# A change to a kernel

A Trainium2 kernel in raw Bass. Each change is traced through the code before it is run; then its result is given, and at the end why.

## The inputs

From the reference program:

~~~python
kernel_name = 'mk_cond_resid_d4_seqx_r8_10d49c'
~~~

The reference program's inputs, by name, type and shape:

~~~text
x: float32 [128, 32, 128]
cond_8: float32 [128, 8]
L0_cond_skill_gate: float32 [8, 128, 512]
L0_cond_skill_up: float32 [8, 128, 512]
L0_cond_skill_down: float32 [8, 512, 128]
L0_cond_shared_gate: float32 [128, 512]
L0_cond_shared_up: float32 [128, 512]
L0_cond_shared_down: float32 [512, 128]
L1_cond_W_base: float32 [128, 128]
L1_cond_b_base: float32 [128]
L1_cond_As: float32 [8, 16, 128]
L1_cond_Bs: float32 [8, 128, 16]
L2_cond_weight: float32 [8, 128, 128]
L2_cond_mask: float32 [128, 128]
L2_cond_bias: float32 [128]
L3_cond_W_up: float32 [8, 256, 128]
L3_cond_b_up: float32 [8, 256]
L3_cond_W_gate: float32 [8, 256, 128]
L3_cond_b_gate: float32 [8, 256]
L3_cond_W_down: float32 [8, 128, 256]
L3_cond_b_down: float32 [8, 128]
~~~

## The kernel

This version passes the check below. Parts that the changes do not touch are left out, as marked.

~~~python
from contextlib import ExitStack
import numpy as np
import concourse.bass as bass
from concourse import mybir
ALU = mybir.AluOpType
ACT = mybir.ActivationFunctionType
AX_X = mybir.AxisListType.X
F32 = mybir.dt.float32
F32R = mybir.dt.float32r
BF16 = mybir.dt.bfloat16
# ... lines 11 to 17 stand in the diff
TOPK, LAYERS = 2, 12
TB = P // S
TB_SHIFT = TB.bit_length() - 1
T0 = (B * TOPK + E * (TB - 1)) // TB
T3 = (B + E * (TB - 1)) // TB
N0, N3 = T0 * TB, T3 * TB
G = 16
NG = B // G
W0 = 3 * I0
W3 = 3 * I3
B3 = 2 * I3 + F
ZC = 4
SC = S // ZC
# ... lines 31 to 45 stand in the diff
    return n + 1
def constants():
    c = np.zeros((P, C_END), np.float32)
    p = np.arange(P)
# ... lines 50 to 56 stand in the diff
    c[:, C_ZC:C_ZC + ZC] = np.arange(ZC)
    for row in range(KY):
        for half in (0, 64):
            c[half + row, C_Y + Y_PART[row // E]] = 1
    return c
def build(nc, consts_d, cond_d, xt_d, w0_d, w1_d, cond_er_d, b1_d, w2_d, mask_d, condt_d, b2_d, w3_d, b3_d, out_d):
    z_d = nc.dram_tensor("layer0_slots", (N0 * S, F), F32, kind="Internal").ap()
    w2_split = nc.dram_tensor("layer2_weight_parts", (3, E, P, F), BF16, kind="Internal").ap()
    b3_split = nc.dram_tensor("layer3_bias_split", (2, P, E * B3 // P), F32, kind="Internal").ap()
    with ExitStack() as ctx:
        def sb(name, shape, dt=F32):
            return ctx.enter_context(nc.sbuf_tensor(name, shape, dt))
        def sem(name):
            return ctx.enter_context(nc.semaphore(name))
        SIZE_A, SIZE_B, SIZE_C, SIZE_D, SIZE_W = 98304, 32768, 16384, 24576, 24576
        SIZE_ALL = SIZE_A + SIZE_B + SIZE_C + SIZE_D + SIZE_W
        sb("arena", [P, SIZE_ALL // 4])
        A = nc.sbuf_base - SIZE_ALL
        RB = A + SIZE_A
        RC = RB + SIZE_B
        RD = RC + SIZE_C
        RW = RD + SIZE_D
        def at(name, offset, shape, dt=F32):
            return nc.alloc_sbuf_tensor_at(name, shape, dt, offset=offset)
# ... lines 81 to 83 left out
        res = at("residual", RC, [P, B, S])
# ... lines 85 to 87 left out
        h = at("hidden", RW + 4096, [P, 2, 512])
        hh = at("hidden_hi", RW + 8192, [P, 2, 512], F32R)
        hl = at("hidden_lo", RW + 12288, [P, 2, 512], F32R)
# ... lines 91 to 101 stand in the diff
        mask = at("mask", RD + 12288, [P, F])
        w1raw = at("w1_raw", RD + 12800, [P, 3 * F])
        er_raw = at("cond_er_raw", RD + 14336, [P, B])
        yraw = at("cond_t_raw", RD + 14848, [P, B])
        yp = at("cond_t_parts", RD + 15360, [P, 3, B], BF16)
        ysum = at("cond_t_sum", RD + 16128, [P, B])
# ... lines 108 to 136 stand in the diff
        rt = sb("route_scratch", [P, 24, E])
        oh = sb("onehots", [P, 2, E])
        pair = sb("pairs_bf16", [P, 2 * E], BF16)
# ... lines 140 to 144 left out
        pos = sb("pos", [P, 3])
        idx = sb("gather_rows", [P, ZC, 2], I32)
        rw = sb("rw", [P, 2])
# ... lines 148 to 158 stand in the diff
        yres = sb("tile_rest", [P, 2, F])
        b1 = sb("b1", [P, 1])
        b2 = sb("b2", [P, 1])
# ... lines 162 to 171 stand in the diff
        stage_free = sem("stage_free")
        ld_late = sem("ld_late")
        ld_g = [sem(f"ld_gather{i}") for i in range(ZC)]
        ld_w3 = [sem(f"ld_w3{i}") for i in range(2)]
        route = sem("route_step")
# ... lines 177 to 182 left out
        slots_done = sem("slots_done")
        tables = sem("tables_done")
        consts_done = sem("consts_done")
        x_hi = sem("x_hi")
        x_lo = sem("x_lo")
# ... lines 188 to 191 left out
        sh_gate, sh_up, sh_gelu, sh_mul, sh_hi, sh_lo, sh_down, sh_out = (
            sem("sh_" + n) for n in ("gate", "up", "gelu", "mul", "hi", "lo", "down", "out"))
        (m_xs, m_gate, m_up, m_gelu, m_mul, m_turn, m_hi, m_lo, m_down, m_rest, m_out) = (
            sem("moe_" + n) for n in ("xs", "gate", "up", "gelu", "mul", "turn", "hi", "lo", "down", "rest", "out"))
        z_done = sem("z_stored")
        z_free = sem("z_free")
# ... lines 198 to 219 stand in the diff
            sp.dma_start(b2[:, :], b2_d).then_inc(ld_c, 16)
            nb = B // LOADC
# ... lines 222 to 246 left out
            for k in range(3):
                sp.dma_start(w2_split[k].rearrange("g o t -> o g t"), w2p[:, k, :, :]).then_inc(w2_split_done, 16)
            sp.wait_ge(w2_split_done, 48)
            sp.wait_ge(m_down, finished(T0 - 1))
            for half in range(2):
# ... lines 252 to 294 stand in the diff
                pool.tensor_tensor(xt[:, g * G:(g + 1) * G, 1, :], xraw[:, g * G:(g + 1) * G, :],
                                   xt[:, g * G:(g + 1) * G, 0, :].bitcast(F32), ALU.subtract).then_inc(x_lo, 1)
# ... lines 297 to 307 left out
            def bring(dst, src, table, i, used, ready):
                _, rows = nc.values_load_multi_w_load_instructions(
                    table[0:1, bass.ds(2 * TB * i, 2 * TB)], engines=POOL, min_val=0, max_val=B - 1,
                    skip_runtime_bounds_check_because="the table holds batches")
                for half in range(2):
                    pool.wait_ge(used, reusable(2 * i + half))
                    for q in range(TB):
                        last = pool.tensor_copy(dst[:, half, :, q, :],
                                                src[:, bass.ds(rows[TB * half + q], 1), :, :].rearrange("p a k s -> p (a k) s"))
                    last.then_inc(ready, 1)
# ... lines 318 to 325 left out
            for g in range(-2, NG):
                if g + 2 < NG:
                    n = g + 2
                    pool.wait_ge(l_x1h, n + 1)
                    pool.tensor_tensor(x1l[:, n % 3, :], x1[:, n % 3, :], x1h[:, n % 3, :].bitcast(F32), ALU.subtract).then_inc(l_x1l, 1)
                if 0 <= g + 1 < NG:
# ... lines 332 to 350 stand in the diff
            act.activation(sc[:, 7:8], kc[:, 0:1], ACT.Gelu_apprx_tanh)
            for g in range(NG):
                if g == 2:
                    act.wait_ge(ld_w[0], 16)
                    act.copy(ws[:, 0, :], stage[:, 0, :]).then_inc(ws_hi, 1)
# ... lines 356 to 365 left out
            def expert_hi(e, buf, count):
                act.wait_ge(ld_w[buf], 16 * count)
                act.copy(wx[:, bass.ds(e, 1), 0, :].rearrange("p a n -> p (a n)"), stage[:, buf, :]).then_inc(wx_hi, 1)
            def sh_act(g, last, e, buf, count):
                for c in range(4):
                    if not (last and c == 3):
                        sh_gelu_chunk(4 * g + c + 1, (c + 1) % 4)
                    sh_hi_chunk(4 * g + c, c)
# ... lines 374 to 385 stand in the diff
                act.activation(gt[:, par, :], bank(2 * par), ACT.Gelu_apprx_tanh).then_inc(m_gelu, 1)
            def hi(t, par):
                act.wait_ge(m_turn, finished(t))
                act.wait_ge(m_down, reusable(t))
                act.copy(hh[:, par, :], bank(4 + par)).then_inc(m_hi, 1)
            def rest(t, par):
# ... lines 392 to 412 left out
            for g in range(-3, NG - 1):
# ... lines 414 to 421 left out
                if 0 <= g + 1 < NG:
                    n = g + 1
                    act.wait_ge(l_hs, n + 1)
                    if n >= 2:
# ... lines 426 to 441 stand in the diff
                act.activation(st[:, par, :], bank(par, I3), ACT.Silu).then_inc(e_silu, 1)
            def hi3(t, par):
# ... lines 444 to 465 stand in the diff
                dve.sem_inc(s, CREDIT)
            steps = [0]
            def step(ins):
                steps[0] += 1
                ins.then_inc(route, 1)
                dve.wait_ge(route, steps[0])
# ... lines 472 to 475 left out
            dve.tensor_scalar(sc[:, 1:2], sc[:, 0:1], -1.0, None, ALU.mult).then_inc(max_done, 1)
            dve.tensor_copy(ident_r[:, 0:P], ident).then_inc(consts_done, 1)
# ... lines 478 to 484 stand in the diff
            step(dve.tensor_scalar(oh[:, 0, :], desc, sc[:, 2:3], None, ALU.is_equal))
            step(dve.scalar_tensor_tensor(out=rt[:, 3, :], in0=oh[:, 0, :], scalar=-3.0e38, in1=cond[:, :],
# ... lines 487 to 520 left out
            def route_slots():
                step(dve.tensor_tensor(prod[:, 0, :], rt[:, 10, :], oh[:, 0, :], ALU.mult))
# ... lines 523 to 528 stand in the diff
                dve.tensor_scalar(sel3[:, :], iota[:, 0:N3], pos[:, 2:3], None, ALU.is_equal).then_inc(sel_done, 1)
                dve.tensor_scalar(before3[:, :], iota[:, 0:N3], pos[:, 2:3], None, ALU.is_gt).then_inc(sel_done, 1)
            def route_experts():
                t4 = kc[0:1, C_T4:C_T4 + 72]
                for l, (n, table) in enumerate(((72, expert0), (40, expert3))):
                    step(dve.tensor_tensor(cmp_t[0:1, :, 0:n], t4[:, None, 0:n].to_broadcast([1, E, n]),
                                           end[0:1, l, :].unsqueeze(2).to_broadcast([1, E, n]), ALU.is_ge))
# ... lines 536 to 549 stand in the diff
            def sh_mul_chunk(n, c):
                dve.wait_ge(sh_up, n + 1)
                dve.wait_ge(sh_gelu, finished(n))
                dve.wait_ge(sh_lo, reusable(n))
# ... lines 554 to 650 left out
            for g in range(-3, NG):
# ... lines 652 to 660 left out
                if 0 <= g + 1 < NG:
                    n = g + 1
                    dve.wait_ge(l_a, n + 1)
                    if n >= 1:
                        dve.wait_ge(l_hsl, n)
                    dve.tensor_tensor(grp(hs[:, :]), grp(bank(2 + n % 2)), er[:, None, :].to_broadcast([P, 4, B]), ALU.mult).then_inc(l_hs, 1)
                if g >= 0:
# ... lines 668 to 686 stand in the diff
                dve.tensor_tensor(h3[:, par, :], st[:, par, :], ps[:, par, I3:2 * I3], ALU.mult).then_inc(e_mul, 1)
# ... lines 688 to 710 stand in the diff
                pe.sem_inc(s, CREDIT)
            def split_product(out, w, m, start=True, stop=True):
                for n, (a, b) in enumerate(((0, 0), (0, 1), (1, 0))):
                    last = pe.matmul(out, w[a], m[b], start=start and n == 0, stop=stop and n == 2)
                return last
# ... lines 716 to 743 left out
            sh_in(0, 1, 1)
            with pe.Fori(0, NG // 2 - 1) as i:
# ... lines 746 to 755 stand in the diff
                _, e = nc.values_load_multi_w_load_instructions(
                    table[0:1, bass.ds(start, count)], engines=PE, min_val=0, max_val=E - 1,
                    skip_runtime_bounds_check_because="the table holds experts")
                return e
            def both_products(out, x, w, e, inner, start, last_stop):
                halves = out.rearrange("p (k n) -> p k n", k=2)
                for c in range(inner // P):
                    down = w[:, bass.ds(e, 1), :, 2 * inner + c * P:2 * inner + (c + 1) * P].rearrange("p a k n -> p (a k) n")
                    for n, v in enumerate(x):
                        last = pe.matmul(halves, v[:, c * P:(c + 1) * P], down, start=start and c == 0 and n == 0,
                                         stop=last_stop and c == inner // P - 1 and n == 1, skip_group_check=True)
                return last
            def weights(w, e, k, a, b):
                return w[:, bass.ds(e, 1), k, a:b].rearrange("p a n -> p (a n)")
# ... lines 770 to 806 left out
            for g in range(-2, NG):
                if g + 2 < NG:
# ... lines 809 to 812 left out
                    for s in range(4):
                        col = (4 * (n % 2) + s) * F
                        last = pe.transpose(bank(n % 2)[:, s * P:(s + 1) * P], gath[:, n // 2, 0, col:col + F], ident)
                    last.then_inc(l_turn, 1)
                if 0 <= g + 1 < NG:
# ... lines 818 to 821 left out
                    split_product(bank(2 + n % 2), A_, (x1h[:, n % 3, :], x1l[:, n % 3, :])).then_inc(l_a, 1)
                if g >= 0:
                    if g >= 2:
                        pe.wait_ge(l_x2, g - 1)
# ... lines 826 to 863 stand in the diff
                pe.wait_ge(e_lo, reusable(t))
# ... lines 865 to 895 stand in the diff
    from concourse import mybir as _mybir
    from concourse.bass_utils import run_bass_kernel_spmd as _run
# ... lines 898 to 903 left out
    w3 = _np.stack([mlp(u.T, g.T, d.T, I3) for u, g, d in zip(v["L3_cond_W_up"], v["L3_cond_W_gate"], v["L3_cond_W_down"])])
    w1 = _np.concatenate([v["L1_cond_As"].reshape(P, F).T, v["L1_cond_W_base"].T,
                          v["L1_cond_Bs"].transpose(0, 2, 1).reshape(P, F)], axis=1)
    rows = _np.zeros((2, 64, B), cond.dtype)
    rows[:, 0:KY] = _np.tile(cond.T, (KY // E, 1))
    arrays = {
# ... lines 910 to 916 left out
        "w_layer2": v["L2_cond_weight"].transpose(1, 0, 2),
        "mask": v["L2_cond_mask"],
# ... lines 919 to 925 stand in the diff
    args = [nc.dram_tensor(k, a.shape, _mybir.dt.from_np(a.dtype), kind="ExternalInput").ap() for k, a in arrays.items()]
    args.append(nc.dram_tensor("out", (N3, S, F), _mybir.dt.float32, kind="ExternalOutput").ap())
# ... lines 928 to 930 left out
~~~

## The check

Each version is built for the chip and then run in the instruction-level simulator with its race detector on. The run must end, and the outputs must be finite and agree with the reference within bounds. A version can fail by a data race, a semaphore race, a deadlock, NaN or inf, wrong values, a read of memory that it has not written, or a refusal by the build. The simulator fills memory that was never written with NaN and refuses most reads of bytes that still belong to an earlier tile.

## Change 1, to the kernel above

~~~diff
--- before.py
+++ after.py
@@ -11,7 +11,7 @@
 I32 = mybir.dt.int32
 POOL = (mybir.EngineType.Pool,)
 PE = (mybir.EngineType.PE,)
-SP = (mybir.EngineType.SP,)
+DVE = (mybir.EngineType.DVE,)
 P = 128
 B, S, F = 128, 32, 128
 E, I0, I3, R = 8, 512, 256, 16
@@ -31,15 +31,21 @@
 LOADC = 4
 CREDIT = 2
 C_ID, C_U, C_ONE, C_B = 0, 128, 256, 384
-C_DESC = 385
+C_DESC = 512
 C_IOTA = C_DESC + E
 C_T4 = C_IOTA + N0
 C_ZC = C_T4 + 72
 C_Y = C_ZC + ZC
-C_END = C_Y + 3
+C_Q = C_Y + 3
+C_S = C_Q + TB
+C_END = C_S + 1
 W_PART = (0, 0, 1, 1, 0, 2)
 Y_PART = (0, 1, 0, 1, 2, 0)
 KY = E * len(W_PART)
+HB = B // 2
+OB = 512 // HB
+U = 8
+NU = B // U
 def finished(n):
     return n + 1 + CREDIT
 def reusable(n):
@@ -50,7 +56,9 @@
     c[:, C_ID:C_ID + P] = np.eye(P)
     c[:, C_U:C_U + P] = p[:, None] < p[None, :]
     c[:, C_ONE:C_ONE + P] = 1
-    c[:, C_B] = p
+    c[:, C_B:C_B + P] = p[:, None]
+    c[:, C_Q:C_Q + TB] = p[:, None] // S == np.arange(TB)
+    c[:, C_S] = p % S
     c[:, C_DESC:C_DESC + E] = E - np.arange(E)
     c[:, C_IOTA:C_IOTA + N0] = np.arange(N0)
     c[:, C_T4:C_T4 + 72] = TB * np.arange(72)
@@ -91,11 +99,16 @@
         xs = at("tile_x", RW + 16384, [P, 2, 2, TB, S], F32R)
         ysb = at("tile_out", RW + 18432, [P, 2, 2, F])
         cmp_t = at("tile_compare", RW + 20480, [P, E, 72])
+        tmp3 = at("slot_tmp3", RW + 16384, [P, 2, N3])
         sel0 = at("slot_onehot0", RW + 22784, [P, N0], BF16)
         sel3 = at("slot_onehot3", RW + 23360, [P, N3], BF16)
         before3 = at("slot_before3", RW + 23680, [P, N3], BF16)
-        wstk = at("w2_stack", A + 49152, [64 + KY, F // 2, F], BF16)
-        wbot = at("w_bot", A + 65536, [P, B, F])
+        hs = at("adapter_h", A, [P, 512])
+        x1 = at("x1", A + 2048, [P, 3, 512])
+        x1h = at("x1_hi", A + 8192, [P, 3, 512], F32R)
+        x1l = at("x1_lo", A + 14336, [P, 3, 512], F32R)
+        hsh = at("adapter_hi", A + 20480, [P, 2, 512], F32R)
+        hsl = at("adapter_lo", A + 24576, [P, 2, 512], F32R)
         gath = at("gathered", RB, [P, ZC, TOPK, SC * F])
         w2raw = at("w2_raw", RD, [P, E, F])
         w2p = at("w2_parts", RD + 4096, [P, 3, E, F], BF16)
@@ -108,29 +121,27 @@
         b3raw = at("b3_raw", RD + 16896, [P, E * B3 // P])
         b3h = at("b3_hi", RD + 17408, [P, E * B3 // P], F32R)
         b3l = at("b3_lo", RD + 17920, [P, E * B3 // P], F32R)
-        x1 = at("x1", RW, [P, 3, 512])
-        x1h = at("x1_hi", RW + 6144, [P, 3, 512], F32R)
-        x1l = at("x1_lo", RW + 12288, [P, 3, 512], F32R)
-        hsh = at("adapter_hi", RW + 18432, [P, 2, 512], F32R)
-        hsl = at("adapter_lo", RD + 18432, [P, 2, 512], F32R)
-        w3raw = at("w3_raw", RW + 18432, [P, 2, W3])
-        hs = at("adapter_h", A, [P, 512])
+        wbot = [at(f"w_bot{i}", A + 65536 * i, [P, HB, 2, F], F32R) for i in range(2)]
+        x3s = at("x3_slots", RD, [P, N3 + TB, S])
+        rest2 = at("layer2_rest", RD + 20480, [P, 2, U, S])
+        wstk = at("w2_stack", RW, [64 + KY, F // 2, F], BF16)
+        x2hl = at("x2_hi_lo", RW + 16384, [P, 2, G, 2, S], F32R)
         w3 = at("w3_hi_lo", A, [P, E, 2, W3], F32R)
-        x3t = at("x3_hi_lo", A + 49152, [P, B, 2, S], F32R)
-        b3 = at("b3_rows", RD, [2, E, B3], F32R)
-        st = at("silu_out", RW, [P, 2, I3])
-        h3 = at("hidden3", RW + 2048, [P, 2, I3])
-        h3h = at("hidden3_hi", RW + 4096, [P, 2, I3], F32R)
-        h3l = at("hidden3_lo", RW + 6144, [P, 2, I3], F32R)
-        xs3 = at("tile_x3", RW + 8192, [P, 2, 2, TB, S], F32R)
-        osb = at("tile_out3", RW + 10240, [P, 2, 2, F])
-        yres3 = at("tile_rest3", RW + 12288, [P, 2, F])
+        b3 = at("b3_up_gate", A + 49152, [2, E, 2 * I3], F32R)
+        b3d = at("b3_down", RW + 6144, [2, E, F], F32R)
+        w3raw = at("w3_raw", RW, [P, 2, W3])
+        RH = A + 65536
+        st = at("silu_out", RH, [P, 2, I3])
+        h3 = at("hidden3", RH + 2048, [P, 2, I3])
+        h3h = at("hidden3_hi", RH + 4096, [P, 2, I3], F32R)
+        h3l = at("hidden3_lo", RH + 6144, [P, 2, I3], F32R)
+        xs3 = at("tile_x3", RH + 8192, [P, 4, 2, P], F32R)
+        osb = at("tile_out3", RH + 12288, [P, 4, F])
+        yres3 = at("tile_rest3", RH + 14336, [P, 2, F])
         kc = sb("constants", [P, C_END])
-        kb = sb("constants_bf16", [P, 257], BF16)
+        kb = sb("constants_bf16", [P, 4 * P], BF16)
         ident = kc[:, C_ID:C_ID + P]
-        before = kb[:, 0:P]
-        ones = kb[:, P:2 * P]
-        batch = kb[:, 2 * P:2 * P + 1]
+        ident_b, before, ones, batch = (kb[:, n * P:(n + 1) * P] for n in range(4))
         ident_r = sb("identity_zero_identity", [P, 3 * P], F32R)
         ones_r = sb("ones_r", [2, P], F32R)
         cond = sb("cond", [P, E])
@@ -148,11 +159,12 @@
         wt = sb("top_weights", [P, 2])
         sc = sb("scalars", [P, 8])
         batch0 = sb("slot_batch0", [1, N0], I32)
-        batch3 = sb("slot_batch3", [1, N3], I32)
+        slot3 = sb("batch_slot3", [1, B], I32)
+        pos3 = sb("slot3_bf16", [P, 1], BF16)
         expert0 = sb("tile_expert0", [1, 72], I32)
         expert3 = sb("tile_expert3", [1, 40], I32)
-        row3 = sb("slot_row3", [1, N3], I32)
-        tmp3 = sb("slot_tmp3", [1, 2, N3])
+        row3 = sb("out_rows3", [P, T3], I32)
+        row_now = sb("out_row_of_store", [P, 4], I32)
         w1 = sb("w1_hi_lo", [P, 2, 3 * F], F32R)
         er = sb("cond_er", [P, B])
         ystk = sb("cond_stack", [P, B], BF16)
@@ -162,10 +174,12 @@
         ps = ctx.enter_context(nc.psum_tensor("ps", [P, 8, 512], F32))
         def bank(n, width=512):
             return ps[:, n, 0:width]
-        def dbank(n, start=0, end=F):
-            return ps[:, bass.ds(n, 1), start:end].rearrange("p a n -> p (a n)")
         def gen_out(n):
-            return F // 2 * (n % 2) + 4 * (n // 2)
+            return F // 2 * (n % 2) + OB * (n % 16 // 2)
+        def gen_bank(n):
+            return 2 * (n // 2 % 3) + n % 2
+        def gen_slot(n, k):
+            return wbot[n // 16][:, :, k, gen_out(n):gen_out(n) + OB].rearrange("p b o -> p o b")
         ld_c = sem("ld_constants")
         ld_x = [sem(f"ld_x{i}") for i in range(LOADC)]
         ld_w = [sem(f"ld_stage{i}") for i in range(2)]
@@ -198,22 +212,23 @@
         w2_parts, w2_split_done, w2_stack = (sem("w2_" + n) for n in ("parts", "split", "stack"))
         w1_hi, w1_lo = sem("w1_hi"), sem("w1_lo")
         y_stk, er_done = sem("y_stack"), sem("er_done")
-        gen_mm, gen_act, gen_dve = sem("gen_mm"), sem("gen_act"), sem("gen_dve")
+        gen_mm, gen_hi, gen_lo = sem("gen_mm"), sem("gen_hi"), sem("gen_lo")
+        x2_hi, x2_lo = sem("x2_hi"), sem("x2_lo")
+        x3_clear = sem("x3_slots_cleared")
         mix1, mix2, wt_done = sem("mix1"), sem("mix2"), sem("wt_done")
         (l_turn, l_x1, l_x1h, l_x1l, l_a, l_hs, l_hsh, l_hsl, l_o, l_x2) = (
             sem("l1_" + n) for n in ("turn", "x1", "x1h", "x1l", "a", "hs", "hsh", "hsl", "o", "x2"))
         b3_hi, b3_lo, b3_rows = sem("b3_hi"), sem("b3_lo"), sem("b3_rows")
         w3_hi, w3_lo = sem("w3_hi"), sem("w3_lo")
-        q_mm, q_x3, q_hi, q_lo = (sem("l2_" + n) for n in ("mm", "x3", "hi", "lo"))
-        (e_xs, e_in, e_silu, e_mul, e_turn, e_hi, e_lo, e_down, e_rest, e_out) = (
-            sem("l3_" + n) for n in ("xs", "in", "silu", "mul", "turn", "hi", "lo", "down", "rest", "out"))
-        out_pair = [sem(f"out_pair{i}") for i in range(2)]
-        out_free = sem("out_free")
+        q_mm, q_rest, q_sum, q_x3 = (sem("l2_" + n) for n in ("mm", "rest", "sum", "x3"))
+        (e_xhi, e_xlo, e_in, e_silu, e_mul, e_turn, e_hi, e_lo, e_down, e_rest, e_out) = (
+            sem("l3_" + n) for n in ("x_hi", "x_lo", "in", "silu", "mul", "turn", "hi", "lo", "down", "rest", "out"))
+        row_set = sem("out_row_set")
+        stored = [sem(f"out_stored{i}") for i in range(4)]
         block = ctx.enter_context(nc.Block())
         @block.sync
         def _(sp):
             sp.sem_inc(z_free, CREDIT)
-            sp.sem_inc(out_free, CREDIT)
             sp.dma_start(kc[:, :], consts_d).then_inc(ld_c, 16)
             sp.dma_start(cond[:, :], cond_d).then_inc(ld_c, 16)
             sp.dma_start(b1[:, :], b1_d).then_inc(ld_c, 16)
@@ -252,43 +267,30 @@
                 for n, k in enumerate(W_PART):
                     row = 64 * half + E * n
                     sp.dma_start(wstk[row:row + E, :, :], w2_split[k, :, 64 * half:64 * half + 64]).then_inc(w2_stack, 16)
-            sp.wait_ge(l_o, NG)
+            sp.wait_ge(b3_lo, 1)
+            sp.wait_ge(b3_hi, 1)
+            sp.dma_start(b3_split[0], b3h[:, :].bitcast(F32)).then_inc(b3_rows, 16)
+            sp.dma_start(b3_split[1], b3l[:, :].bitcast(F32)).then_inc(b3_rows, 16)
+            sp.wait_ge(b3_rows, 32)
+            sp.wait_ge(gen_mm, 32)
             for e in range(E):
                 if e >= 2:
                     sp.wait_ge(w3_lo, e - 1)
                 sp.dma_start(w3raw[:, e % 2, :], w3_d[e]).then_inc(ld_w3[e % 2], 16)
-            sp.wait_ge(b3_lo, 1)
-            sp.wait_ge(b3_hi, 1)
-            sp.wait_ge(y_stk, 1)
-            sp.wait_ge(w1_lo, 1)
-            sp.wait_ge(er_done, 1)
-            sp.dma_start(b3_split[0], b3h[:, :].bitcast(F32)).then_inc(b3_rows, 16)
-            sp.dma_start(b3_split[1], b3l[:, :].bitcast(F32)).then_inc(b3_rows, 16)
-            sp.wait_ge(b3_rows, 32)
-            sp.dma_start(b3[:, :, :].rearrange("p a b -> p (a b)").bitcast(F32),
-                         b3_split.rearrange("k p n -> k (p n)")).then_inc(b3_rows, 16)
-            def store(i, parity, count):
-                sp.wait_ge(e_out, finished(2 * i + 1))
-                _, rows = nc.values_load_multi_w_load_instructions(
-                    row3[0:1, bass.ds(2 * TB * i, 2 * TB)], engines=SP, min_val=0, max_val=N3 - 1,
-                    skip_runtime_bounds_check_because="the table holds a permutation of the rows")
-                for half in range(2):
-                    for q in range(TB):
-                        sp.dma_start(out_d[bass.ds(rows[TB * half + q], 1)].rearrange("a s f -> (a s) f"),
-                                     osb[q * S:(q + 1) * S, parity, half, :]).then_inc(out_pair[parity], 16)
-            per = 16 * 2 * TB
-            with sp.Fori(0, T3 // 4) as i:
-                for parity in range(2):
-                    store(2 * i + parity, parity, i)
-                    sp.wait_ge(out_pair[parity], per * (i + 1))
-                    sp.sem_inc(out_free, 1)
-            for n in range(T3 // 4 * 2, T3 // 2):
-                store(n, n % 2, n // 2)
-                sp.wait_ge(out_pair[n % 2], per * (n // 2 + 1))
+                if e == 1:
+                    rows = b3_split.rearrange("k p n -> k (p n)")
+                    up_gate = E * 2 * I3
+                    sp.dma_start(b3d[:, :, :].rearrange("p a b -> p (a b)").bitcast(F32), rows[:, up_gate:]).then_inc(b3_rows, 16)
+                    sp.wait_ge(q_mm, NU // 2)
+                    sp.dma_start(b3[:, :, :].rearrange("p a b -> p (a b)").bitcast(F32), rows[:, :up_gate]).then_inc(b3_rows, 16)
+            for k in range(4):
+                sp.wait_ge(stored[k], 16 * (1 + (T3 - k + 3) // 4))
         @block.gpsimd
         def _(pool):
             pool.sem_inc(m_up, CREDIT)
-            pool.sem_inc(stage_free, 1)
+            pool.sem_inc(stage_free, CREDIT)
+            for k in range(4):
+                pool.sem_inc(stored[k], 16)
             for g in range(2, NG):
                 pool.wait_ge(x_hi, g + 1)
                 pool.wait_ge(x_lo, g)
@@ -332,19 +334,46 @@
                     n = g + 1
                     pool.wait_ge(l_hsh, n + 1)
                     pool.tensor_tensor(hsl[:, n % 2, :], hs[:, :], hsh[:, n % 2, :].bitcast(F32), ALU.subtract).then_inc(l_hsl, 1)
-            for n in range(NG):
-                pool.wait_ge(q_hi, n + 1)
-                pool.tensor_tensor(x3t[:, n * G:(n + 1) * G, 1, :], x1[:, n % 2, :].rearrange("p (b s) -> p b s", s=S),
-                                   x3t[:, n * G:(n + 1) * G, 0, :].bitcast(F32), ALU.subtract).then_inc(q_lo, 1)
-                pool.wait_ge(w3_hi, n + 1)
-                pool.tensor_tensor(w3[:, n, 1, :], w3raw[:, n % 2, :], w3[:, n, 0, :].bitcast(F32), ALU.subtract).then_inc(w3_lo, 1)
-            pool.sem_inc(e_in, CREDIT)
-            pool.wait_ge(q_lo, NG)
-            with pool.Fori(0, T3 // 2) as i:
-                bring(xs3, x3t, batch3, i, e_in, e_xs)
+            pool.wait_ge(b3_rows, 32)
+            pool.wait_ge(w2_split_done, 48)
+            pool.wait_ge(y_stk, 1)
+            pool.wait_ge(er_done, 1)
+            pool.wait_ge(w1_lo, 1)
+            pool.memset(x3s[:, :, :], 0.0).then_inc(x3_clear, 1)
+            def x2_lo_part(n):
+                pool.wait_ge(x2_hi, n + 1)
+                pool.tensor_tensor(x2hl[:, n % 2, :, 1, :], res[:, n * G:(n + 1) * G, :],
+                                   x2hl[:, n % 2, :, 0, :].bitcast(F32), ALU.subtract).then_inc(x2_lo, 1)
+            x2_lo_part(0)
+            x2_lo_part(1)
+            for u in range(NU):
+                pool.wait_ge(q_rest, u + 1)
+                pool.tensor_tensor(rest2[:, u % 2, :, :], rest2[:, u % 2, :, :], res[:, u * U:(u + 1) * U, :],
+                                   ALU.add).then_inc(q_sum, 1)
+                if u % 2 == 1 and u // 2 + 2 < NG:
+                    x2_lo_part(u // 2 + 2)
+            def x3_lo_part(t, k):
+                pool.wait_ge(e_xhi, t + 1)
+                pool.tensor_tensor(xs3[:, k, 1, :].rearrange("p (q s) -> p q s", s=S), x3s[:, bass.ds(t * TB, TB), :],
+                                   xs3[:, k, 0, :].rearrange("p (q s) -> p q s", s=S).bitcast(F32), ALU.subtract).then_inc(e_xlo, 1)
+            def store(t, k):
+                pool.wait_ge(e_out, finished(t))
+                pool.tensor_copy(row_now[:, k:k + 1], row3[:, bass.ds(t, 1)]).then_inc(row_set, 1)
+                pool.wait_ge(row_set, t + 1)
+                pool.indirect_dma_start(out_d.rearrange("b s f -> (b s) f"),
+                                        bass.IndirectOffsetOnAxis(ap=row_now[:, k:k + 1], axis=0),
+                                        osb[:, k, :], None).then_inc(stored[k], 16)
+            for t in range(3):
+                x3_lo_part(t, t)
+            with pool.Fori(0, (T3 - 2) // 4) as i:
+                for k in range(4):
+                    x3_lo_part(4 * i + k + 3, (k + 3) % 4)
+                    store(4 * i + k, k)
+            store(T3 - 2, (T3 - 2) % 4)
+            store(T3 - 1, (T3 - 1) % 4)
         @block.scalar
         def _(act):
-            for s in (sh_gelu, m_rest, e_rest):
+            for s in (sh_gelu, m_rest):
                 act.sem_inc(s, CREDIT)
             act.wait_ge(max_done, 1)
             act.activation(rt[:, 0, :], cond[:, :], ACT.Exp, bias=sc[:, 1:2]).then_inc(exp_done, 1)
@@ -374,12 +403,11 @@
                     if c == 1 and e is not None:
                         expert_hi(e, buf, count)
             sh_gelu_chunk(0, 0)
-            sh_act(0, False, 0, 1, 1)
-            expert_hi(1, 0, 2)
-            with act.Fori(0, (NG - 2) // 2) as i:
-                sh_act(2 * i + 1, False, 2 * i + 2, 1, i + 2)
-                sh_act(2 * i + 2, False, 2 * i + 3, 0, i + 3)
-            sh_act(NG - 1, True, None, 0, 0)
+            with act.Fori(0, NG // 2 - 1) as i:
+                sh_act(2 * i, False, 2 * i, 1, i + 1)
+                sh_act(2 * i + 1, False, 2 * i + 1, 0, i + 2)
+            sh_act(NG - 2, False, NG - 2, 1, NG // 2)
+            sh_act(NG - 1, True, NG - 1, 0, NG // 2 + 1)
             def gelu(t, par):
                 act.wait_ge(m_gate, t + 1)
                 act.wait_ge(m_mul, reusable(t))
@@ -426,16 +454,37 @@
                         act.wait_ge(l_o, n - 1)
                     act.copy(hsh[:, n % 2, :], hs[:, :]).then_inc(l_hsh, 1)
             act.activation(sc[:, 7:8], kc[:, 0:1], ACT.Silu)
+            def x2_hi_part(n):
+                act.copy(x2hl[:, n % 2, :, 0, :], res[:, n * G:(n + 1) * G, :]).then_inc(x2_hi, 1)
+            def gen_hi_part(n):
+                act.wait_ge(gen_mm, n + 1)
+                act.copy(gen_slot(n, 0), bank(gen_bank(n)).rearrange("p (o b) -> p o b", o=OB)).then_inc(gen_hi, 1)
+            def rest2_part(u):
+                act.wait_ge(q_mm, u + 1)
+                if u >= 2:
+                    act.wait_ge(q_x3, u - 1)
+                act.activation(rest2[:, u % 2, :, :], bank(6 + u % 2).rearrange("p (b k s) -> p b k s", k=2, s=S)[:, :, 1, :],
+                               ACT.Identity, bias=b2[:, 0:1]).then_inc(q_rest, 1)
+                if u % 2 == 1 and u // 2 + 2 < NG:
+                    x2_hi_part(u // 2 + 2)
+            act.wait_ge(l_x2, NG)
             act.wait_ge(l_hsl, NG)
-            for n in range(0, F // 4, 2):
-                act.wait_ge(gen_mm, n + 1)
-                act.copy(wbot[:, :, gen_out(n):gen_out(n) + 4].rearrange("p b o -> p o b"),
-                         bank(n % 8).rearrange("p (o b) -> p o b", o=4)).then_inc(gen_act, 1)
-            for n in range(NG):
-                act.wait_ge(q_x3, n + 1)
-                act.copy(x3t[:, n * G:(n + 1) * G, 0, :], x1[:, n % 2, :].rearrange("p (b s) -> p b s", s=S)).then_inc(q_hi, 1)
-                act.wait_ge(ld_w3[n % 2], 16 * (n // 2 + 1))
-                act.copy(w3[:, n, 0, :], w3raw[:, n % 2, :]).then_inc(w3_hi, 1)
+            for n in range(2):
+                x2_hi_part(n)
+            for n in range(16):
+                gen_hi_part(n)
+            act.wait_ge(x3_clear, 1)
+            for u in range(NU // 2):
+                gen_hi_part(16 + 2 * u)
+                gen_hi_part(17 + 2 * u)
+                rest2_part(u)
+            for e in range(E):
+                rest2_part(NU // 2 + e)
+                act.wait_ge(ld_w3[e % 2], 16 * (e // 2 + 1))
+                act.copy(w3[:, e, 0, :], w3raw[:, e % 2, :]).then_inc(w3_hi, 1)
+            act.activation(sc[:, 7:8], kc[:, 0:1], ACT.Silu)
+            def x3_hi_part(t, k):
+                act.copy(xs3[:, k, 0, :].rearrange("p (q s) -> p q s", s=S), x3s[:, bass.ds(t * TB, TB), :]).then_inc(e_xhi, 1)
             def silu(t, par):
                 act.wait_ge(e_in, finished(t))
                 act.wait_ge(e_mul, reusable(t))
@@ -444,22 +493,25 @@
                 act.wait_ge(e_turn, finished(t))
                 act.wait_ge(e_down, reusable(t))
                 act.copy(h3h[:, par, :], bank(2 + par, I3)).then_inc(e_hi, 1)
-            def rest3(i, par):
-                t = 2 * i + par
+            def rest3(t, k):
                 act.wait_ge(e_down, finished(t))
                 act.wait_ge(e_out, reusable(t))
-                act.copy(yres3[:, par, :], dbank(2 * (i % 2) + par + 4, F, 2 * F)).then_inc(e_rest, 1)
+                act.copy(yres3[:, k % 2, :], ps[:, 4 + k, F:2 * F]).then_inc(e_rest, 1)
+            act.wait_ge(q_x3, NU)
+            for t in range(3):
+                x3_hi_part(t, t)
             silu(0, 0)
             silu(1, 1)
             hi3(0, 0)
-            with act.Fori(0, T3 // 2 - 1) as i:
-                for par in range(2):
-                    silu(2 * i + 2 + par, par)
-                    hi3(2 * i + 1 + par, 1 - par)
-                    rest3(i, par)
+            with act.Fori(0, (T3 - 2) // 4) as i:
+                for k in range(4):
+                    silu(4 * i + k + 2, k % 2)
+                    x3_hi_part(4 * i + k + 3, (k + 3) % 4)
+                    hi3(4 * i + k + 1, (k + 1) % 2)
+                    rest3(4 * i + k, k)
             hi3(T3 - 1, 1)
-            rest3(T3 // 2 - 1, 0)
-            rest3(T3 // 2 - 1, 1)
+            rest3(T3 - 2, 0)
+            rest3(T3 - 1, 1)
         @block.vector
         def _(dve):
             for s in (sh_mul, m_mul, sh_lo, m_lo, e_mul, e_lo, sh_out, m_out, e_out):
@@ -478,7 +530,7 @@
             dve.tensor_scalar(ident_r[:, P:2 * P], ident, 0.0, None, ALU.mult).then_inc(consts_done, 1)
             dve.tensor_copy(ident_r[:, 2 * P:3 * P], ident).then_inc(consts_done, 1)
             dve.tensor_copy(ones_r[:, :], kc[0:2, C_ONE:C_ONE + P]).then_inc(consts_done, 1)
-            step(dve.tensor_copy(kb[:, :], kc[:, C_U:C_U + 257]))
+            step(dve.tensor_copy(kb[:, :], kc[:, 0:4 * P]))
             step(dve.tensor_scalar(rt[:, 1, :], cond[:, :], sc[:, 0:1], None, ALU.is_equal))
             step(dve.tensor_tensor(rt[:, 2, :], rt[:, 1, :], desc, ALU.mult))
             step(dve.tensor_reduce(sc[:, 2:3], rt[:, 2, :], AX_X, ALU.max))
@@ -523,6 +575,7 @@
                 step(dve.tensor_tensor(prod[:, 1, :], rt[:, 10, :], oh[:, 1, :], ALU.mult))
                 step(dve.tensor_tensor(prod[:, 2, :], rt[:, 11, :], oh[:, 0, :], ALU.mult))
                 step(dve.tensor_reduce(pos[:, :], prod[:, :, :], AX_X, ALU.add))
+                step(dve.tensor_copy(pos3[:, :], pos[:, 2:3]))
                 step(dve.tensor_scalar(sel0[:, :], iota, pos[:, 0:1], None, ALU.is_equal))
                 dve.scalar_tensor_tensor(out=sel0[:, :], in0=iota, scalar=pos[:, 1:2], in1=sel0[:, :],
                                          op0=ALU.is_equal, op1=ALU.add).then_inc(sel_done, 1)
@@ -536,14 +589,18 @@
                     step(dve.tensor_reduce(tmp3[0:1, 0, 0:n], cmp_t[0:1, :, 0:n].rearrange("p e t -> p t e"), AX_X, ALU.add))
                     step(dve.tensor_scalar(table[:, :], tmp3[0:1, 0, 0:n], float(E - 1), None, ALU.min))
             def route_tables():
+                step(dve.tensor_copy(batch0[:, :], ps[0:1, 7, 0:N0]))
+                step(dve.tensor_copy(slot3[:, :], ps[0:1, 7, N0:N0 + B]))
                 dve.wait_ge(slots_done, 1)
-                step(dve.tensor_copy(batch0[:, :], ps[0:1, 7, 0:N0]))
-                step(dve.tensor_copy(batch3[:, :], ps[0:1, 6, 0:N3]))
-                step(dve.scalar_tensor_tensor(out=tmp3[:, 0, :], in0=kc[0:1, C_IOTA:C_IOTA + N3], scalar=float(B),
-                                              in1=ps[0:1, 6, 2 * N3:3 * N3], op0=ALU.add, op1=ALU.subtract))
-                step(dve.tensor_scalar(tmp3[:, 1, :], ps[0:1, 6, N3:2 * N3], -1.0, 1.0, ALU.mult, ALU.add))
+                step(dve.scalar_tensor_tensor(out=tmp3[:, 0, :], in0=kc[:, C_IOTA:C_IOTA + N3], scalar=float(B),
+                                              in1=ps[:, 6, 2 * N3:3 * N3], op0=ALU.add, op1=ALU.subtract))
+                step(dve.tensor_scalar(tmp3[:, 1, :], ps[:, 6, N3:2 * N3], -1.0, 1.0, ALU.mult, ALU.add))
                 step(dve.tensor_tensor(tmp3[:, 0, :], tmp3[:, 0, :], tmp3[:, 1, :], ALU.mult))
-                step(dve.tensor_tensor(row3[:, :], tmp3[:, 0, :], ps[0:1, 6, 0:N3], ALU.add))
+                step(dve.tensor_tensor(tmp3[:, 0, :], tmp3[:, 0, :], ps[:, 6, 0:N3], ALU.add))
+                by_tile = tmp3[:, :, :].rearrange("p k (t q) -> p k t q", q=TB)
+                step(dve.tensor_tensor(by_tile[:, 1], by_tile[:, 0], kc[:, None, C_Q:C_Q + TB].to_broadcast([P, T3, TB]), ALU.mult))
+                step(dve.tensor_reduce(tmp3[:, 0, 0:T3], by_tile[:, 1], AX_X, ALU.add))
+                step(dve.tensor_scalar(row3[:, :], tmp3[:, 0, 0:T3], float(S), kc[:, C_S:C_S + 1], ALU.mult, ALU.add))
                 for k in range(TOPK):
                     dve.scalar_tensor_tensor(out=idx[:, :, k], in0=pos[:, k:k + 1].to_broadcast([P, ZC]), scalar=float(ZC),
                                              in1=kc[:, C_ZC:C_ZC + ZC], op0=ALU.mult, op1=ALU.add).then_inc(tables, 1)
@@ -668,19 +725,39 @@
                     dve.wait_ge(l_o, g + 1)
                     dve.scalar_tensor_tensor(out=cols(g), in0=grp(bank(4 + g % 2)), scalar=b1[:, 0:1], in1=grp(x1[:, g % 3, :]),
                                              op0=ALU.add, op1=ALU.add).then_inc(l_x2, 1)
-            dve.wait_ge(l_hsl, NG)
-            for n in range(1, F // 4, 2):
-                dve.wait_ge(gen_mm, n + 1)
-                dve.tensor_copy(wbot[:, :, gen_out(n):gen_out(n) + 4].rearrange("p b o -> p o b"),
-                                bank(n % 8).rearrange("p (o b) -> p o b", o=4)).then_inc(gen_dve, 1)
-            dve.wait_ge(l_x2, NG)
-            for n in range(NG):
-                dve.wait_ge(q_mm, n + 1)
-                if n >= 2:
-                    dve.wait_ge(q_lo, n - 1)
-                dve.scalar_tensor_tensor(out=x1[:, n % 2, :], in0=bank(n % 4), scalar=b2[:, 0:1],
-                                         in1=res[:, n * G:(n + 1) * G, :].rearrange("p b s -> p (b s)"),
-                                         op0=ALU.add, op1=ALU.add).then_inc(q_x3, 1)
+            def gen_lo_part(n):
+                dve.wait_ge(gen_hi, n + 1)
+                dve.tensor_tensor(gen_slot(n, 1), bank(gen_bank(n)).rearrange("p (o b) -> p o b", o=OB),
+                                  gen_slot(n, 0).bitcast(F32), ALU.subtract).then_inc(gen_lo, 1)
+            def x3_part(u, slots):
+                dve.wait_ge(q_sum, u + 1)
+                for j in range(U):
+                    last = dve.tensor_tensor(x3s[:, bass.ds(slots[j], 1), :].rearrange("p a s -> p (a s)"),
+                                             ps[:, 6 + u % 2, 2 * j * S:(2 * j + 1) * S], rest2[:, u % 2, j, :], ALU.add)
+                last.then_inc(q_x3, 1)
+            def slots_of(n):
+                _, slots = nc.values_load_multi_w_load_instructions(
+                    slot3[0:1, n * G:(n + 1) * G], engines=DVE, min_val=0, max_val=N3 - 1,
+                    skip_runtime_bounds_check_because="the table holds slots")
+                return slots
+            for n in range(16):
+                gen_lo_part(n)
+            dve.wait_ge(x3_clear, 1)
+            for u in range(NU // 2):
+                gen_lo_part(16 + 2 * u)
+                gen_lo_part(17 + 2 * u)
+                if u >= 1:
+                    if u % 2 == 1:
+                        slots = slots_of(u // 2)
+                    x3_part(u - 1, slots[(u - 1) % 2 * U:])
+            for e in range(E):
+                u = NU // 2 - 1 + e
+                if u % 2 == 0:
+                    slots = slots_of(u // 2)
+                x3_part(u, slots[u % 2 * U:])
+                dve.wait_ge(w3_hi, e + 1)
+                dve.tensor_tensor(w3[:, e, 1, :], w3raw[:, e % 2, :], w3[:, e, 0, :].bitcast(F32), ALU.subtract).then_inc(w3_lo, 1)
+            x3_part(NU - 1, slots[U:])
             def mul3(t, par):
                 dve.wait_ge(e_silu, t + 1)
                 dve.wait_ge(e_turn, reusable(t))
@@ -688,23 +765,22 @@
             def lo3(t, par):
                 dve.wait_ge(e_hi, t + 1)
                 dve.tensor_tensor(h3l[:, par, :], bank(2 + par, I3), h3h[:, par, :].bitcast(F32), ALU.subtract).then_inc(e_lo, 1)
-            def result3(i, par):
-                dve.wait_ge(e_rest, finished(2 * i + par))
-                dve.tensor_tensor(osb[:, bass.ds(i % 2, 1), par, :].rearrange("p a n -> p (a n)"), yres3[:, par, :],
-                                  dbank(2 * (i % 2) + par + 4), ALU.add).then_inc(e_out, 1)
+            def result3(t, k):
+                dve.wait_ge(e_rest, t + 1)
+                dve.tensor_tensor(osb[:, k, :], yres3[:, k % 2, :], bank(4 + k, F), ALU.add).then_inc(e_out, 1)
             mul3(0, 0)
             mul3(1, 1)
             lo3(0, 0)
-            with dve.Fori(0, T3 // 2 - 1) as i:
-                dve.wait_ge(out_free, reusable(i))
-                for par in range(2):
-                    mul3(2 * i + 2 + par, par)
-                    lo3(2 * i + 1 + par, 1 - par)
-                    result3(i, par)
+            with dve.Fori(0, (T3 - 2) // 4) as i:
+                for k in range(4):
+                    mul3(4 * i + k + 2, k % 2)
+                    lo3(4 * i + k + 1, (k + 1) % 2)
+                    dve.wait_ge(stored[k], 16 * (i + 1))
+                    result3(4 * i + k, k)
             lo3(T3 - 1, 1)
-            dve.wait_ge(out_free, reusable(T3 // 2 - 1))
-            result3(T3 // 2 - 1, 0)
-            result3(T3 // 2 - 1, 1)
+            for t in (T3 - 2, T3 - 1):
+                dve.wait_ge(stored[t % 4], 16 * (t // 4 + 1))
+                result3(t, t % 4)
         @block.tensor
         def _(pe):
             for s in (sh_down, m_turn, m_down, e_turn, e_down):
@@ -746,10 +822,11 @@
                 sh_pe(2 * i, 0, False)
                 sh_pe(2 * i + 1, 1, False)
             pe.wait_ge(sel_done, 3)
-            pe.matmul(ps[0:1, 7, 0:N0], batch, sel0[:, :], start=True, stop=True)
-            pe.matmul(ps[0:1, 6, 0:N3], batch, sel3[:, :], start=True, stop=True)
-            pe.matmul(ps[0:1, 6, N3:2 * N3], ones[:, 0:1], sel3[:, :], start=True, stop=True)
-            pe.matmul(ps[0:1, 6, 2 * N3:3 * N3], ones[:, 0:1], before3[:, :], start=True, stop=True).then_inc(slots_done, 1)
+            pe.matmul(ps[0:1, 7, 0:N0], batch[:, 0:1], sel0[:, :], start=True, stop=True)
+            pe.matmul(ps[0:1, 7, N0:N0 + B], pos3[:, :], ident_b, start=True, stop=True)
+            pe.matmul(ps[:, 6, 0:N3], batch, sel3[:, :], start=True, stop=True)
+            pe.matmul(ps[:, 6, N3:2 * N3], ones, sel3[:, :], start=True, stop=True)
+            pe.matmul(ps[:, 6, 2 * N3:3 * N3], ones, before3[:, :], start=True, stop=True).then_inc(slots_done, 1)
             sh_pe(NG - 2, 0, False)
             sh_pe(NG - 1, 1, True)
             def experts(table, start, count):
@@ -826,38 +903,51 @@
                     split_product(bank(4 + g % 2), WB, (x1h[:, g % 3, :], x1l[:, g % 3, :]), stop=False)
                     pe.wait_ge(l_hsl, g + 1)
                     split_product(bank(4 + g % 2), BB, (hsh[:, g % 2, :], hsl[:, g % 2, :]), start=False).then_inc(l_o, 1)
+            def gen_pair(n):
+                if n >= 6:
+                    pe.wait_ge(gen_lo, n - 4)
+                b0 = n // 16 * HB
+                for k in range(OB):
+                    for half in range(2):
+                        row = 64 * half
+                        last = pe.matmul(ps[:, gen_bank(n + half), k * HB:(k + 1) * HB],
+                                         wstk[row:row + KY, OB * (n % 16 // 2) + k, :],
+                                         ystk[row:row + KY, b0:b0 + HB], start=True, stop=True)
+                last.then_inc(gen_mm, 2)
+            def unit(u):
+                pe.wait_ge(x2_lo, u // 2 + 1)
+                if u >= 2:
+                    pe.wait_ge(q_x3, u - 1)
+                for j in range(U):
+                    b = u * U + j
+                    x = x2hl[:, b // G % 2, b % G, :, :].rearrange("p k s -> p (k s)")
+                    for k in range(2):
+                        last = pe.matmul(ps[:, 6 + u % 2, 2 * j * S:2 * (j + 1) * S], wbot[b // HB][:, b % HB, k, :], x,
+                                         start=k == 0, stop=k == 1)
+                last.then_inc(q_mm, 1)
             pe.wait_ge(w2_stack, 16 * 2 * len(W_PART))
             pe.wait_ge(y_stk, 1)
             pe.wait_ge(l_x2, NG)
-            for n in range(0, F // 4, 2):
-                if n >= 8:
-                    pe.wait_ge(gen_act, n // 2 - 3)
-                    pe.wait_ge(gen_dve, n // 2 - 3)
-                for k in range(4):
-                    for half in range(2):
-                        row = 64 * half
-                        last = pe.matmul(ps[:, (n + half) % 8, k * B:(k + 1) * B], wstk[row:row + KY, 2 * n + k, :],
-                                         ystk[row:row + KY, :], start=True, stop=True)
-                last.then_inc(gen_mm, 2)
-            pe.wait_ge(gen_act, F // 8)
-            pe.wait_ge(gen_dve, F // 8)
-            for n in range(NG):
-                if n >= 4:
-                    pe.wait_ge(q_x3, n - 3)
-                for k in range(G):
-                    b = n * G + k
-                    last = pe.matmul(ps[:, n % 4, k * S:(k + 1) * S], wbot[:, b, :], res[:, b, :], start=True, stop=True)
-                last.then_inc(q_mm, 1)
-            def gate_up3(t, par, ybank, e):
-                pe.wait_ge(e_xs, t + 1)
+            for n in range(0, 16, 2):
+                gen_pair(n)
+            for u in range(NU // 2):
+                gen_pair(16 + 2 * u)
+                if u == 0:
+                    pe.wait_ge(gen_lo, 16)
+                unit(u)
+            pe.wait_ge(gen_lo, 32)
+            for u in range(NU // 2, NU):
+                unit(u)
+            def gate_up3(t, k, e):
+                pe.wait_ge(e_xlo, t + 1)
                 pe.wait_ge(e_mul, reusable(t))
-                x = [xs3[:, par, k, :, :].rearrange("p q s -> p (q s)") for k in range(2)]
-                for k in range(2):
-                    pe.matmul(dbank(ybank, 0, 2 * F), x[k], ident_r[:, k * P:(k + 2) * P], start=k == 0, stop=False,
+                x = [xs3[:, k, n, :] for n in range(2)]
+                for n in range(2):
+                    pe.matmul(bank(4 + k, 2 * F), x[n], ident_r[:, n * P:(n + 2) * P], start=n == 0, stop=False,
                               skip_group_check=True)
-                w = [weights(w3, e, k, 0, 2 * I3) for k in range(2)]
-                split_product(bank(par), x, w, stop=False)
-                pe.matmul(bank(par), ones_r[:, :], b3[:, bass.ds(e, 1), 0:2 * I3].rearrange("p a n -> p (a n)"),
+                w = [weights(w3, e, n, 0, 2 * I3) for n in range(2)]
+                split_product(bank(k % 2), x, w, stop=False)
+                pe.matmul(bank(k % 2), ones_r[:, :], b3[:, bass.ds(e, 1), :].rearrange("p a n -> p (a n)"),
                           start=False, stop=True).then_inc(e_in, 1)
             def turn3(t, par):
                 pe.wait_ge(e_mul, finished(t))
@@ -865,31 +955,29 @@
                 for c in range(2):
                     last = pe.transpose(bank(2 + par)[:, c * P:(c + 1) * P], h3[:, par, c * P:(c + 1) * P], ident)
                 last.then_inc(e_turn, 1)
-            def down3(t, par, ybank, e):
+            def down3(t, k, e):
                 pe.wait_ge(e_lo, finished(t))
-                both_products(dbank(ybank, 0, 2 * F), (h3h[:, par, :], h3l[:, par, :]), w3, e, I3, False, False)
-                pe.matmul(dbank(ybank), ones_r[:, :], b3[:, bass.ds(e, 1), 2 * I3:B3].rearrange("p a n -> p (a n)"),
+                both_products(bank(4 + k, 2 * F), (h3h[:, k % 2, :], h3l[:, k % 2, :]), w3, e, I3, False, False)
+                pe.matmul(bank(4 + k, F), ones_r[:, :], b3d[:, bass.ds(e, 1), :].rearrange("p a n -> p (a n)"),
                           start=False, stop=True, skip_group_check=True).then_inc(e_down, 1)
-            pe.wait_ge(q_x3, NG)
             pe.wait_ge(w3_lo, E)
-            pe.wait_ge(b3_rows, 48)
+            pe.wait_ge(b3_rows, 64)
             pe.wait_ge(consts_done, 4)
-            e0, e1 = experts(expert3, 0, 2)
-            gate_up3(0, 0, 4, e0)
-            gate_up3(1, 1, 5, e1)
+            e = experts(expert3, 0, 2)
+            gate_up3(0, 0, e[0])
+            gate_up3(1, 1, e[1])
             turn3(0, 0)
-            with pe.Fori(0, T3 // 2 - 1) as i:
-                e = experts(expert3, 2 * i, 4)
-                for par in range(2):
-                    pe.wait_ge(e_out, reusable(2 * i + par))
-                    gate_up3(2 * i + 2 + par, par, 2 * ((i + 1) % 2) + par + 4, e[2 + par])
-                    turn3(2 * i + 1 + par, 1 - par)
-                    down3(2 * i + par, par, 2 * (i % 2) + par + 4, e[par])
-            e0, e1 = experts(expert3, T3 - 2, 2)
+            with pe.Fori(0, (T3 - 2) // 4) as i:
+                e = experts(expert3, 4 * i, 6)
+                for k in range(4):
+                    pe.wait_ge(e_out, 4 * i + k + 1)
+                    gate_up3(4 * i + k + 2, (k + 2) % 4, e[k + 2])
+                    turn3(4 * i + k + 1, (k + 1) % 2)
+                    down3(4 * i + k, k, e[k])
+            e = experts(expert3, T3 - 2, 2)
             turn3(T3 - 1, 1)
-            last_pair = T3 // 2 - 1
-            down3(T3 - 2, 0, 4 + 2 * (last_pair % 2), e0)
-            down3(T3 - 1, 1, 5 + 2 * (last_pair % 2), e1)
+            down3(T3 - 2, (T3 - 2) % 4, e[0])
+            down3(T3 - 1, (T3 - 1) % 4, e[1])
 def kernel(**inputs):
     import numpy as _np
     import concourse.bacc as _bacc
@@ -919,7 +1007,8 @@
         "cond_rows": rows.reshape(P, B),
         "b_layer2": v["L2_cond_bias"].reshape(F, 1),
         "w_layer3": w3,
-        "b_layer3": _np.concatenate([v["L3_cond_b_up"], v["L3_cond_b_gate"], v["L3_cond_b_down"]], axis=1).reshape(P, E * B3 // P),
+        "b_layer3": _np.concatenate([_np.concatenate([v["L3_cond_b_up"], v["L3_cond_b_gate"]], axis=1).reshape(-1),
+                                    v["L3_cond_b_down"].reshape(-1)]).reshape(P, E * B3 // P),
     }
     nc = _bacc.Bacc("TRN2", target_bir_lowering=False, num_devices=1)
     arrays = {"in_" + k: _np.ascontiguousarray(a) for k, a in arrays.items()}
~~~

### Trace

1. Hunks in order.
- SP register engine tuple becomes DVE. C_B widens to 128 columns; C_Q and C_S are new. HB=64, OB=8, U=8, NU=16.
- Arena: tmp3 moves to RW+16384. x1, x1h, x1l, hsh and hsl move to A. wbot becomes two hi/lo halves at A and A+65536. x3s and rest2 go in RD; wstk, x2hl, w3raw and b3d in RW; layer 3 scratch at RH.
- kb grows; batch3 gives way to slot3 and pos3; row3 becomes [P,38]; row_now is new.
- Semaphores: gen_hi, gen_lo, x2_hi, x2_lo, x3_clear, q_rest, q_sum, e_xhi, e_xlo, row_set and stored[4] arrive; gen_act, gen_dve, q_hi, q_lo, e_xs, out_pair and out_free go.
- SP: b3 and w3 loads are rearranged, and stores leave this queue.
- Pool: stage_free credit is 2, stored gets 16 each, `pool.sem_inc(e_in, CREDIT)` is deleted, and memset, sums, x3_lo_part and indirect stores are added.
- ACT: e_rest loses its credit; expert order, gen_hi_part, rest2_part, x3_hi_part and rest3 change.
- DVE: route_tables, gen_lo_part, x3_part and result3 change.
- PE: slot matmuls, gen_pair, unit and the layer 3 loop change. The host bias layout changes.

2. Sizes. TB=4, T3=(128+24)//4=38, N3=152, T0=70, N0=280. kc has 512+8+280+72+4+3+4+1=884 columns, up 528 bytes per partition, and kb is up 510. tmp3 leaves its own allocation (1216 bytes) and row3 drops 456 bytes, so the total shrinks. No space question remains.

3. Overlays. wbot[0] covers A to A+65536, over x1, x1h, x1l, hsh and hsl. ACT waits `l_x2, NG` and `l_hsl, NG` before gen_hi_part(0). l_x2 reaches 8 only after l_o, so PE has finished reading them. wbot[1] ends at A+131072, exactly the end of RB, so it covers gath but stops before res at RC. x3s takes 156*32*4=19968 bytes from RD and rest2 starts at RD+20480; they are disjoint. The memset waits for b3_rows 32, w2_split_done, y_stk, er_done and w1_lo, which cover the printed RD tenants.

4. Weights over wbot[0]. w3 copy e comes after rest2_part(8+e), which waits q_mm 9+e. Units 0 to 7 use batches 0 to 63, so wbot[0] is finished. b3 at A+49152 waits `q_mm, NU // 2`=8. w3raw at RW overwrites wstk after `gen_mm, 32`: 16 pairs times 2 is 32, so that wait can be met and is enough. b3_rows reaches 32+16+16=64, matching PE's wait.

5. Generation banks. gen_bank cycles 0 to 5. Pair n=6 reuses banks 0 and 1 and waits gen_lo 2, which implies parts 0 and 1 were read by DVE, and gen_hi before that. Pair 30 waits 26, covering parts 24 and 25, the previous users of banks 0 and 1. Unit u uses bank 6+u%2 and waits q_x3 u-1 from u=2. DVE reads the bank after q_sum, hence after ACT's q_rest. No bank conflict appears here.

6. route_tables. The new text has `step(dve.tensor_copy(batch0[:, :], ps[0:1, 7, 0:N0]))` and the slot3 copy before `dve.wait_ge(slots_done, 1)`. Previously the batch0 copy stood behind that wait. What orders them after PE's matmuls into bank 7? Inside the function, nothing does: sel_done runs from DVE to PE, the wrong direction. A wait at the call site on a later PE matmul would do it, since matmuls complete in program order. The call site is in the left-out DVE lines. This stays open as a possible race on bank 7 (or a stale read there).

7. Stores. stored[k] starts at 16 by Pool. DVE waits 16*(i+1) before result3(4i+k): trip 0 passes on the seed and trip 1 needs the DMA of t=k. The SP end waits are 16*11, 16*11, 16*10 and 16*10 for 10, 10, 9 and 9 stores. row_now[:, k] is rewritten only after e_out(t), itself behind stored[k], so the earlier DMA has landed. The counts agree. The Trainium skill's page "DMA: Bandwidth & Descriptors" says a DMA semaphore must be 0 at its first DMA use, and this seed departs from that; the printed code does not show the simulator enforcing it.

8. Credits of layer 3. `finished(n)` is n+1+CREDIT = n+3, so every semaphore waited through it needs a seed of 2.
- e_mul, e_lo, e_out: seeded in DVE's list.
- e_turn, e_down: seeded in PE's list.
- e_rest: the seed is gone, and result3 now waits `e_rest, t + 1`. Consistent.
- e_in: the seed was Pool's `pool.sem_inc(e_in, CREDIT)`, now deleted. Is the waiter changed too? In silu the context line is still `act.wait_ge(e_in, finished(t))`.

9. Could another line seed e_in? The new Pool prologue seeds m_up, stage_free and stored. ACT's list is `(sh_gelu, m_rest)`. The DVE and PE lists lack e_in, and SP seeds z_free. Left-out lines are unchanged from a version where e_in had Pool's seed; a second seed there would have let silu(0) run before gate_up3(0). The only increment left is PE's `.then_inc(e_in, 1)` in gate_up3.

10. Run the start of layer 3. Pool, after e_xhi 1 to 3, gives e_xlo 1 to 3. PE: gate_up3(0, 0) waits e_xlo 1 and e_mul reusable(0)=1, met by the seed 2; e_in becomes 1. gate_up3(1, 1) waits e_xlo 2 and e_mul 2, met; e_in becomes 2. Then turn3(0, 0) waits `e_mul, finished(0)`=3. e_mul is 2.
- DVE: mul3(0, 0) waits e_silu 1, which is 0.
- ACT: silu(0, 0) waits e_in 3, which is 2.
- A third e_in needs gate_up3(2), behind turn3(0) in PE's order. The cycle is ACT on PE, PE on DVE, DVE on ACT.
- Pool's loop runs x3_lo_part(3), waiting e_xhi 4, which ACT produces only after silu(2). Pool cannot help.

11. The stall depends on no timing: with values 2, 2 and 0, all three engines stop before the loops' first trip. SP's final wait on stored stays at the seed of 16.

12. Weighing. Step 8's missing seed stops layer 3 on every schedule, with no output row stored. Step 6's early read of bank 7 comes earlier in time, but depends on an unseen call site. The forecast is a hang, with a race in the route tables as the runner-up.

Verdict before the run: it deadlocks (chance of passing: 3 in 100).

### Result

The version deadlocked.

~~~text
DeadlockException: Deadlock detected!
simulate(): machine quiescent with 5 timeline(s) still parked — deadlock:
  Core 0: ACT waits for PE, PE waits for DVE, DVE waits for ACT.
  The program has branches, so an instruction said to be still to come may never run.
  Core 0: ACT is stuck at I-1078 (EventSemaphore, just before kernel.py:491): l3_in (Sem189) is 2 and must be >= 3. PE I-4492 (Matmult, kernel.py:950) would add 1, but comes 18 instructions after I-4435, where PE is stuck; 3 more instructions would add to it.
  Core 0: PE is stuck at I-4435 (EventSemaphore, just before kernel.py:956): l3_mul (Sem191) is 2 and must be >= 3. DVE I-2975 (TensorTensor, kernel.py:764) would add 1, but comes 1 instruction after I-2974, where DVE is stuck; 5 more instructions would add to it.
  Core 0: DVE is stuck at I-2974 (EventSemaphore, just before kernel.py:764): l3_silu (Sem190) is 0 and must be >= 1. ACT I-1079 (Activation, kernel.py:491) would add 1, but comes 1 instruction after I-1078, where ACT is stuck; 5 more instructions would add to it.
  Core 0: PL is stuck at I-4800 (FusedRegOps, just before kernel.py:357): l3_x_hi (Sem187) is 3 and must be >= 4. ACT I-1100 (TensorCopy, kernel.py:487) would add 1, but comes 12 instructions after I-1078, where ACT is stuck; 3 more instructions would add to it.
  Core 0: SP is stuck at I-237 (EventSemaphore, just after kernel.py:279): out_stored0 (Sem199) is 16 and must be >= 176. PL I-555 (DMACopy, kernel.py:363) would add 16, but comes 6 instructions after I-4800, where PL is stuck; 1 more instruction would add to it.
~~~

## Trying a fix

Steps 8 to 10 hold: l3_in is 2 against `finished(0)`=3, while l3_mul stops at 2 and l3_silu at 0. With `bring` gone, only ACT waits on `e_in`; count `t + 1` suffices. Step 6's bank 7 reads likely need `slots_done` first, so that wait moves too.

~~~diff
--- before.py
+++ after.py
@@ -487,5 +487,5 @@
                 act.copy(xs3[:, k, 0, :].rearrange("p (q s) -> p q s", s=S), x3s[:, bass.ds(t * TB, TB), :]).then_inc(e_xhi, 1)
             def silu(t, par):
-                act.wait_ge(e_in, finished(t))
+                act.wait_ge(e_in, t + 1)
                 act.wait_ge(e_mul, reusable(t))
                 act.activation(st[:, par, :], bank(par, I3), ACT.Silu).then_inc(e_silu, 1)
@@ -590,7 +590,7 @@
                     step(dve.tensor_scalar(table[:, :], tmp3[0:1, 0, 0:n], float(E - 1), None, ALU.min))
             def route_tables():
+                dve.wait_ge(slots_done, 1)
                 step(dve.tensor_copy(batch0[:, :], ps[0:1, 7, 0:N0]))
                 step(dve.tensor_copy(slot3[:, :], ps[0:1, 7, N0:N0 + B]))
-                dve.wait_ge(slots_done, 1)
                 step(dve.scalar_tensor_tensor(out=tmp3[:, 0, :], in0=kc[:, C_IOTA:C_IOTA + N3], scalar=float(B),
                                               in1=ps[:, 6, 2 * N3:3 * N3], op0=ALU.add, op1=ALU.subtract))
~~~

The first `gate_up3` raises `e_in` to 1, so `silu(0, 0)` runs and `mul3` and `turn3` follow. Tile t still waits for its own products, and `xs3` reuse stays behind `silu`. The moved wait was already due two copies later, so it adds no cycle. Layer 3 has not run before: the seeded `stored` counts, the indirect stores and the row tables could hide another fault, but their printed counts agree. Chance of passing: 85 in 100.

The patched version stopped with an error in the simulator.

~~~text
RuntimeError: Attempt to update semaphore #199 out_stored0 in software dma but it must start at 0 and instead its value is 16
~~~

### A second try, on top of the first

The first fault is gone: the run now passes the start of layer 3 and reaches a store, where another fault that the deadlock hid shows. The message says that out_stored0 must start at 0 for a software DMA and is 16. The 16 comes from the added `pool.sem_inc(stored[k], 16)`; the first `.then_inc(stored[k], 16)` on an `indirect_dma_start` meets it. All four semaphores carry that seed, so the other three would fail alike. A repair drops the seed and takes 16 off each wait that counted it: `16 * i` in the DVE loop, `16 * (t // 4)` for the last two tiles, and `16 * ((T3 - k + 3) // 4)` on SP, that is 160, 160, 144 and 144 for 10, 10, 9 and 9 stores.

~~~diff
--- before.py
+++ after.py
@@ -285,11 +285,9 @@
                     sp.dma_start(b3[:, :, :].rearrange("p a b -> p (a b)").bitcast(F32), rows[:, :up_gate]).then_inc(b3_rows, 16)
             for k in range(4):
-                sp.wait_ge(stored[k], 16 * (1 + (T3 - k + 3) // 4))
+                sp.wait_ge(stored[k], 16 * ((T3 - k + 3) // 4))
         @block.gpsimd
         def _(pool):
             pool.sem_inc(m_up, CREDIT)
             pool.sem_inc(stage_free, CREDIT)
-            for k in range(4):
-                pool.sem_inc(stored[k], 16)
             for g in range(2, NG):
                 pool.wait_ge(x_hi, g + 1)
@@ -776,9 +774,9 @@
                     mul3(4 * i + k + 2, k % 2)
                     lo3(4 * i + k + 1, (k + 1) % 2)
-                    dve.wait_ge(stored[k], 16 * (i + 1))
+                    dve.wait_ge(stored[k], 16 * i)
                     result3(4 * i + k, k)
             lo3(T3 - 1, 1)
             for t in (T3 - 2, T3 - 1):
-                dve.wait_ge(stored[t % 4], 16 * (t // 4 + 1))
+                dve.wait_ge(stored[t % 4], 16 * (t // 4))
                 result3(t, t % 4)
         @block.tensor
~~~

Every store semaphore now starts at 0. Trip 0 waits for 0 and passes; trip i waits for the i stores already made from that `osb` slot, and the next store's increment follows this wait through `e_out`. Tiles 36 and 37 wait for 144, nine stores each. The remaining risk is what the stopped run had not yet checked: the row table, the indirect offsets and the output values. Chance of passing: 87 in 100.

The patched version passed the check.

The run confirms both count repairs in the simulator; the patched version was not run on a chip. The patch cures the missing `e_in` credit and the seeded DMA semaphores. The four output slots keep their overlap. The first try called `bring` gone, but its definition stays; what the change removed is its layer 3 call, the one that waited on `e_in`. Moving the `slots_done` wait rested on a guess at the left-out call site. No run tested that hunk alone, so it is not proven and may be order that was not needed.

## Why change 1 failed

The deciding rule is the code's own credit arithmetic: a wait through `finished` adds `CREDIT`, so its semaphore needs that seed. Before the change, Pool's `pool.sem_inc(e_in, CREDIT)` supplied it, and the seed also served the tile copies that `bring` made. The same waits on a chip could not be met either, so it would hang (not run).

The second rule is that a semaphore which a software DMA increments starts at 0. It is stated in the Trainium skill's page "DMA: Bandwidth & Descriptors", and the simulator enforces it for a software DMA. Before the change `out_pair` had no printed seed, and the starting credit stood on the separate `out_free`. The cure counts stores from 0 instead.

The trace in hindsight. Steps 8 to 10 decided the first failure. Step 6 rested on the left-out call site of `route_tables`. The first failing run reported no race there before it stopped, and the moved wait was never tested alone, so what orders the bank 7 reads remains unprinted. Step 7 noticed the seed on `stored` and left open whether the simulator objects. The first run issued no output store and could not tell; the next run refused the seed at a store. The first try's forecast named the seeded counts as a risk but checked only that they agree, and agreement does not make a seed legal on a software DMA's semaphore. The patched version starts these semaphores at 0 and passed.

To carry over. When a change removes a semaphore's starting credit, recount every remaining wait on that semaphore, including those that add the credit through a helper such as `finished`, and run the first trip with the real values. When it adds a starting credit, check that no software DMA increments that semaphore; if one does, put the offset in the waits, or the credit on a separate semaphore, as with `out_free`.
